# A change to a kernel

A Trainium2 kernel in Tile for eight cores. Each change is traced through the code before it is run; then its result is given, and at the end why.

## The inputs

From the reference program:

~~~python
kernel_name = 'mk_flamingo_gated_d1_seqx_r4_35ea8f'
~~~

The reference program's inputs, by name, type and shape, before any split over the cores:

~~~text
x: bfloat16 [2, 512, 1024]
ctx_4096: bfloat16 [2, 1024, 1024]
g_xattn: bfloat16 [1]
g_ffn: bfloat16 [1]
L0_xattn_x1_scale: bfloat16 [1]
L0_xattn_x1_zp: bfloat16 [1]
L0_xattn_x2_scale: bfloat16 [1]
L0_xattn_x2_zp: bfloat16 [1]
L0_ffn_W: bfloat16 [1024, 1024]
L0_ffn_b: bfloat16 [1024]
L0_ffn_A: bfloat16 [8, 16, 1024]
L0_ffn_B: bfloat16 [8, 1024, 16]
L0_ffn_router_W: bfloat16 [8, 1024]
L0_ffn_router_b: bfloat16 [8]
~~~

## The kernel

This version passes the check below.

~~~python
from concourse import mybir, bass
from concourse.libnrt import logical_to_physical_core_id, get_dma_mask_from_physical, PhysicalAddress
ET = mybir.EngineType
ALU = mybir.AluOpType
AF = mybir.ActivationFunctionType
BF = mybir.dt.bfloat16
HF = mybir.dt.float16
F32 = mybir.dt.float32
AX = mybir.AxisListType
def input_shard_spec():
    return {
        "x": ("core_a", ("core_b", "hbm"), None),
        "ctx_4096": ("core_a", None, "hbm"),
        "L0_ffn_W": (("hbm", "core_a", "core_b"), None),
        "L0_ffn_b": ("hbm",),
        "L0_ffn_B": (None, "hbm", None),
    }
class Arm:
    def __init__(self, arm):
        base = arm.logical - arm.logical % 8
        self.me = arm.logical % 8
        self.phys = [logical_to_physical_core_id(base + r) for r in range(8)]
        self.pas = [PhysicalAddress.from_phys(p) for p in self.phys]
    def mask(self, a, b):
        return get_dma_mask_from_physical(self.phys[a], self.phys[b])
    def send(self, cc, dst, src, sem, r, mask=None, **kw):
        m = self.mask(self.me, r) if mask is None else mask
        cc.remote_dma(dst, src, remote_sem=sem, pid=self.pas[r].pnc, routing_id=self.pas[r].rid, dma_engine_mask=m, **kw)
    def send8(self, cc, dst, src, sem, r, **kw):
        far = 0
        for o in (2, 4, 6):
            m = self.mask(self.me, self.me ^ o)
            if bin(m).count("1") <= 8:
                far |= m
        m = self.mask(self.me, r)
        if bin(m).count("1") > 8 and bin(m & ~far).count("1") >= 8:
            m &= ~far
        m = sum([1 << i for i in range(16) if m >> i & 1][:8])
        self.send(cc, dst, src, sem, r, mask=m, **kw)
    def eng(self, a, b):
        return bin(self.mask(a, b)).count("1")
def kernel(tc, ins, outs):
    nc = tc.nc
    x, ctx, W, Am, Bm = ins["x"], ins["ctx_4096"], ins["L0_ffn_W"], ins["L0_ffn_A"], ins["L0_ffn_B"]
    rW, rb, fb = ins["L0_ffn_router_W"], ins["L0_ffn_router_b"], ins["L0_ffn_b"]
    out = outs[0]
    V, S, G, P = nc.vector, nc.scalar, nc.gpsimd, nc.tensor
    with tc.sbuf_pool(name="sb", bufs=1) as sb, \
            tc.psum_pool(name="pacc", bufs=3) as pacc, \
            tc.psum_pool(name="ptp", bufs=4) as ptp, \
            tc.psum_pool(name="psm", bufs=1) as psm:
        x_sb = sb.tile([128, 2, 512], BF, name="x_sb")
        c_sb = sb.tile([128, 8, 512], BF, name="c_sb")
        w_sb = sb.tile([128, 1024], BF, name="w_sb")
        a_sb = sb.tile([128, 2, 512], BF, name="a_sb")
        b_sb = sb.tile([128, 8, 4, 16], BF, name="b_sb")
        rw_sb = sb.tile([8, 2, 512], BF, name="rw_sb")
        fb_sb = sb.tile([128, 512], BF, name="fb_sb")
        sc16 = sb.tile([128, 6], BF, name="sc16")
        rb16 = sb.tile([128, 8], BF, name="rb16")
        cv = ctx[0, :, :].rearrange("(k p) n -> p k n", p=128)
        def bc(k, n):
            return ins[k][:].rearrange("(o k) -> o k", o=1).to_broadcast([128, n])
        def sld(eng, i, k):
            eng.dma_start(out=sc16[:, i:i + 1], in_=bc(k, 1))
        def T(shape, dt, name):
            return sb.tile(shape, dt, name=name)
        ones_b = T([128, 128], BF, "ones_b")
        idf, idb = T([128, 128], HF, "idf"), T([128, 128], BF, "idb")
        ones = T([128, 512], HF, "ones")
        tmp1 = T([128, 512], F32, "tmp1")
        ind, mk, nhalf = T([128, 8], F32, "ind"), T([128, 2, 2, 2], F32, "mk"), T([128, 2], F32, "nhalf")
        xo, qTo, qTm = T([128, 512], BF, "xo"), T([128, 8, 128], HF, "qTo"), T([128, 8, 128], HF, "qTm")
        st, stm, stt = T([128, 3, 2], F32, "st"), T([128, 2, 2], F32, "stm"), T([128, 2, 2], F32, "stt")
        yTm, tTm = T([128, 2, 4, 128], BF, "yTm"), T([128, 2, 128], BF, "tTm")
        nwm = T([128, 1], F32, "nwm")
        wc, wjk = T([128, 1024], BF, "wc"), T([128, 1024], BF, "wjk")
        ac, asum, nam = T([128, 512], BF, "ac"), T([128, 1], F32, "asum"), T([128, 1], F32, "nam")
        rwr = T([128, 8, 8], BF, "rwr")
        ajk = T([128, 2, 512], BF, "ajk")
        lg, lgm, rv, ov = T([128, 2, 8], F32, "lg"), T([128, 4, 8], F32, "lgm"), T([128, 2, 4, 2, 512], BF, "rv"), T([128, 2, 512], BF, "ov")
        sc, th, inv2, zb = T([128, 6], F32, "sc"), T([128, 2], F32, "th"), T([128, 1], F32, "inv2"), T([128, 2], F32, "zb")
        nzb, gs, cg, s1q = T([128, 1], F32, "nzb"), T([128, 1], F32, "gs"), T([128, 1], F32, "cg"), T([128, 2], F32, "s1q")
        st1, mv, vs, aa = T([128, 12], F32, "st1"), T([128, 2], F32, "mv"), T([128, 1], F32, "vs"), T([128, 1], F32, "aa")
        nm1, bb, q1 = T([128, 1], F32, "nm1"), T([128, 1], F32, "bb"), T([128, 1024], HF, "q1")
        wT, qc = T([128, 2, 4, 4, 128], BF, "wT"), T([128, 8, 512], HF, "qc")
        xp, corr = T([128, 2, 512], F32, "xp"), T([128, 2], F32, "corr")
        x2, sqj, yTo = T([128, 2, 512], BF, "x2"), T([128, 512], BF, "sqj"), T([128, 2, 4, 128], BF, "yTo")
        aT, bT, b2, rwT = T([128, 4, 128], BF, "aT"), T([128, 512], BF, "bT"), T([128, 4, 128], BF, "b2"), T([128, 4, 8], BF, "rwT")
        ssq, va = T([128, 2], F32, "ssq"), T([128, 2], F32, "va")
        rstd, am, R8, mks = T([128, 2], F32, "rstd"), T([128, 2], F32, "am"), T([128, 2, 8], HF, "R8"), T([128, 2], F32, "mks")
        tTo, tTs0, tTs = T([128, 2, 128], BF, "tTo"), T([128, 2, 128], BF, "tTs0"), T([128, 2, 128], BF, "tTs")
        fbt, x2b, thr = T([128, 512], BF, "fbt"), T([128, 2, 512], BF, "x2b"), T([128, 2], F32, "thr")
        ls, nmx, ex, sm1 = T([128, 8], F32, "ls"), T([128, 1], F32, "nmx"), T([128, 8], F32, "ex"), T([128, 1], F32, "sm1")
        ri, exs, rsel, dm = T([128, 1], F32, "ri"), T([128, 8], F32, "exs"), T([128, 1], F32, "rsel"), T([128, 1], F32, "dm")
        def f2(ap):
            return ap.rearrange("p a b -> p (a b)")
        with tc.manual_schedule():
            nc.sync.dma_start(out=x_sb[:, 0, :], in_=x[0, :, 0:512])
            nc.sync.dma_start(out=x_sb[:, 1, :], in_=x[0, :, 512:1024])
            V.memset(dm[:], 0.0)
            S.activation(out=dm[:], in_=dm[:], func=AF.Tanh)
            V.memset(ones[:], 1.0)
            G.memset(ones_b[:], 1.0)
            sld(nc.sync, 0, "L0_xattn_x1_scale")
            sld(nc.sync, 2, "L0_xattn_x2_scale")
            nc.sync.dma_start(out=c_sb[:, 0:2, :], in_=cv[:, 0:2, :])
            sld(nc.sync, 3, "L0_xattn_x2_zp")
            sld(nc.sync, 1, "L0_xattn_x1_zp")
            nc.sync.dma_start(out=c_sb[:, 2:4, :], in_=cv[:, 2:4, :])
            nc.sync.dma_start(out=c_sb[:, 4:6, :], in_=cv[:, 4:6, :])
            nc.sync.dma_start(out=c_sb[:, 6:8, :], in_=cv[:, 6:8, :])
            sld(nc.sync, 4, "g_xattn")
            sld(nc.sync, 5, "g_ffn")
            pid_s = nc.sync.partition_id()
            h_s = pid_s % 2
            pid_a = nc.scalar.partition_id()
            pid_v = nc.vector.partition_id()
            G.dma_start(out=w_sb[:], in_=W[:, :])
            G.memset(idf[:], 0.0)
            G.affine_select(out=idf[:], in_=idf[:], compare_op=ALU.not_equal, fill=1.0, base=0, pattern=[[-1, 128]], channel_multiplier=1)
            V.tensor_copy(out=idb[:], in_=idf[:])
            G.memset(nhalf[:], -0.5)
            G.memset(ind[:], 2.0)
            G.affine_select(out=ind[:], in_=ind[:], compare_op=ALU.is_ge, fill=0.0, base=0, pattern=[[-16, 8]], channel_multiplier=1)
            G.affine_select(out=ind[:], in_=ind[:], compare_op=ALU.is_ge, fill=0.0, base=15, pattern=[[16, 8]], channel_multiplier=-1)
            with tc.collective(replica_groups=[list(range(8))], shared_outs=[wT[:], xo[:], qTm[:], stm[:], yTm[:], tTm[:], lgm[:], rv[:]], sems=18) as cc:
                s_x, s_q, s_st, s_y, s_t, s_lg, s_o, s_w = cc.sems[0], cc.sems[1], cc.sems[2], cc.sems[3:5], cc.sems[5], cc.sems[6], cc.sems[7:15], cc.sems[15:17]
                s_l = cc.sems[17]
                def sends(f):
                    for arm in tc.SwitchCoreId([ET.Pool], n=128):
                        f(Arm(arm))
                sm = psm.tile([128, 512], F32, name="sm")
                def warm(n):
                    for i in range(n):
                        P.matmul(out=sm[:, 384:512], lhsT=ones[:, 0:128], rhs=ones[:, 0:128], start=True, stop=True)
                warm(54)
                V.bn_stats(out=st1[:, 0:6], in_=x_sb[:, 0, :])
                V.bn_stats(out=st1[:, 6:12], in_=x_sb[:, 1, :])
                G.tensor_tensor(out=s1q[:, 0:1], in0=sc16[:, 0:1], in1=sc16[:, 0:1], op=ALU.mult)
                G.tensor_scalar(out=s1q[:, 1:2], in0=s1q[:, 0:1], scalar1=1e-5, scalar2=None, op0=ALU.mult)
                V.bn_aggr(out=mv[:], in_=st1[:])
                V.reciprocal(out=inv2[:], in_=sc16[:, 2:3])
                V.tensor_scalar(out=vs[:], in0=mv[:, 1:2], scalar1=s1q[:, 0:1], scalar2=s1q[:, 1:2], op0=ALU.mult, op1=ALU.add)
                V.tensor_scalar(out=zb[:, 1:2], in0=sc16[:, 3:4], scalar1=1024.0, scalar2=None, op0=ALU.add)
                G.tensor_tensor(out=aa[:], in0=vs[:], in1=nhalf[:, 0:1], op=ALU.pow)
                V.tensor_scalar(out=nm1[:], in0=mv[:, 0:1], scalar1=-1.0, scalar2=None, op0=ALU.mult)
                V.tensor_scalar(out=zb[:, 0:1], in0=sc16[:, 1:2], scalar1=1024.0, scalar2=None, op0=ALU.add)
                S.activation(out=wjk[:], in_=w_sb[:], func=AF.Copy, scale=-1.0 / 1024, accum_out=nwm[:])
                V.tensor_copy(out=sc[:, 0:4], in_=sc16[:, 0:4])
                V.tensor_scalar(out=nzb[:], in0=zb[:, 0:1], scalar1=-1.0, scalar2=None, op0=ALU.mult)
                def c1(eng, k):
                    if eng is S:
                        S.activation(out=qc[:, k:k + 2, :], in_=c_sb[:, k:k + 2, :], func=AF.Identity, bias=zb[:, 1:2], scale=inv2[:])
                    else:
                        V.tensor_scalar(out=qc[:, k:k + 2, :], in0=c_sb[:, k:k + 2, :], scalar1=inv2[:], scalar2=zb[:, 1:2], op0=ALU.mult, op1=ALU.add)
                def c2(k):
                    V.tensor_scalar(out=qc[:, k:k + 2, :], in0=qc[:, k:k + 2, :], scalar1=1024.0, scalar2=1279.0, op0=ALU.max, op1=ALU.min)
                c1(S, 0)
                V.tensor_scalar(out=wc[:], in0=w_sb[:], scalar1=nwm[:], scalar2=None, op0=ALU.add)
                tpw = ptp.tile([128, 8, 128], BF, name="tp")
                for k in range(8):
                    P.transpose(out=tpw[:, k, :], in_=wc[:, k * 128:(k + 1) * 128], identity=idb[:])
                def w_ev(i):
                    off = (pid_a % 2) * 4 if i == 0 else 4 - (pid_a % 2) * 4
                    S.activation(out=wT[:, i, bass.ds(pid_a // 2, 1), :, :].rearrange("p o k n -> p (o k n)"), in_=f2(tpw[:, bass.ds(off, 4), :]), func=AF.Copy)
                def w_send(i, block):
                    def f(A):
                        v = wT[:, i, A.me // 2, :, :].rearrange("p k n -> p (k n)")
                        for d in (4, 6, 2):
                            A.send8(cc, v, v, s_w[i], A.me ^ d, local_sem=s_l)
                        cc.wait_inc(s_l, 24, acquire_for_writing=[v], block_collective=block)
                    sends(f)
                w_ev(0)
                w_send(0, False)
                tph = []
                hs = [slice(i * 512, (i + 1) * 512) for i in range(2)]
                V.scalar_tensor_tensor(out=bb[:], in0=nm1[:], scalar=aa[:], in1=zb[:, 0:1], op0=ALU.mult, op1=ALU.add)
                V.tensor_scalar(out=q1[:], in0=f2(x_sb[:]), scalar1=aa[:], scalar2=bb[:], op0=ALU.mult, op1=ALU.add)
                for i in range(2):
                    V.tensor_scalar(out=q1[:, hs[i]], in0=q1[:, hs[i]], scalar1=1024.0, scalar2=1279.0, op0=ALU.max, op1=ALU.min)
                    tp = ptp.tile([128, 8, 128], HF, name="tp")
                    for k in range(4):
                        P.transpose(out=tp[:, k, :], in_=q1[:, (4 * i + k) * 128:(4 * i + k + 1) * 128], identity=idf[:])
                    tph.append(tp)
                c1(S, 2)
                c2(0)
                V.tensor_scalar(out=qTo[:, 0:4, :], in0=tph[0][:, 0:4, :], scalar1=zb[:, 0:1], scalar2=None, op0=ALU.subtract)
                S.activation(out=qTo[:, 4:8, :], in_=tph[1][:, 0:4, :], func=AF.Identity, bias=nzb[:])
                def q_send(A):
                    A.send(cc, f2(qTm[:]), f2(qTo[:]), s_q, A.me ^ 1)
                    A.send(cc, xo[:], x_sb[:, 1 - A.me % 2, :], s_x, A.me ^ 1)
                sends(q_send)
                S.activation(out=rw_sb[:, 0, 0:1], in_=qTo[0:8, 7, 127:128], func=AF.Copy)
                nc.sync.dma_start(out=rw_sb[:, 0, :], in_=rW[:, bass.ds(h_s * 512, 512)])
                nc.sync.dma_start(out=rw_sb[:, 1, :], in_=rW[:, bass.ds(512 - h_s * 512, 512)])
                av = Am[:, :, :].rearrange("e r d -> (e r) d")
                nc.sync.dma_start(out=a_sb[:, 0, :], in_=av[:, bass.ds(h_s * 512, 512)])
                nc.sync.dma_start(out=a_sb[:, 1, :], in_=av[:, bass.ds(512 - h_s * 512, 512)])
                nc.sync.dma_start(out=b_sb[:].rearrange("p e j r -> p e (j r)"), in_=Bm[:, :, :].rearrange("e (p j) r -> p e (j r)", j=4))
                nc.sync.dma_start(out=fb_sb[:], in_=bc("L0_ffn_b", 512))
                nc.sync.dma_start(out=rb16[:], in_=bc("L0_ffn_router_b", 8))
                S.activation(out=th[:], in_=sc16[:, 4:6], func=AF.Tanh)
                G.memset(mk[:], 1.0 / 332.0)
                for t in range(2):
                    sg, b0 = (128, 0) if t == 0 else (-128, 128)
                    m4 = mk[:, :, :, t]
                    G.affine_select(out=m4, in_=m4, compare_op=ALU.is_ge, fill=0.0, base=b0 - 179, pattern=[[256, 2], [sg, 2]], channel_multiplier=1)
                    G.affine_select(out=m4, in_=m4, compare_op=ALU.is_ge, fill=0.0, base=510 - b0, pattern=[[-256, 2], [-sg, 2]], channel_multiplier=-1)
                c2(2)
                S.activation(out=qc[:, 6, :], in_=c_sb[:, 6, :], func=AF.Identity, bias=zb[:, 1:2], scale=inv2[:])
                c1(V, 4)
                V.tensor_scalar(out=qc[:, 7, :], in0=c_sb[:, 7, :], scalar1=inv2[:], scalar2=zb[:, 1:2], op0=ALU.mult, op1=ALU.add)
                c2(4)
                c2(6)
                w_ev(1)
                w_send(1, True)
                V.tensor_scalar(out=gs[:], in0=sc[:, 0:1], scalar1=sc[:, 2:3], scalar2=th[:, 0:1], op0=ALU.mult, op1=ALU.mult)
                V.tensor_scalar(out=cg[:], in0=gs[:], scalar1=zb[:, 1:2], scalar2=-1.0, op0=ALU.mult, op1=ALU.mult)
                hv = pid_v % 2
                acc = [pacc.tile([128, 512], F32, name="acc") for _ in range(2)]
                def g1_rows(t, qT):
                    for k in range(8):
                        P.matmul(out=sm[:, t:t + 1], lhsT=qT[:, k, :], rhs=ones[:, 0:1], start=(k == 0), stop=(k == 7))
                    V.tensor_scalar(out=corr[:, t:t + 1], in0=sm[:, t:t + 1], scalar1=cg[:], scalar2=None, op0=ALU.mult)
                    xs = xo[:]
                    if t == 0:
                        xs = x_sb[:, bass.ds(hv, 1), :].rearrange("p o n -> p (o n)")
                    V.tensor_scalar(out=xp[:, t, :], in0=xs, scalar1=corr[:, t:t + 1], scalar2=None, op0=ALU.add)
                def g1(t, qT, ks):
                    for k in ks:
                        P.matmul(out=acc[t][:], lhsT=qT[:, k, :], rhs=qc[:, k, :], start=(k == 0), stop=(k == 7))
                G.tensor_copy(out=b2[:].rearrange("p j (e r) -> p e j r", r=16), in_=b_sb[:])
                def x2_ev(t):
                    V.scalar_tensor_tensor(out=x2[:, t, :], in0=acc[t][:], scalar=gs[:], in1=xp[:, t, :], op0=ALU.mult, op1=ALU.add, accum_out=st[:, t, 0:1])
                def x2_sq(t):
                    S.activation(out=sqj[:], in_=x2[:, t, :], func=AF.Square, accum_out=st[:, t, 1:2])
                def x2_tr(t):
                    tp = ptp.tile([128, 8, 128], BF, name="tp")
                    for c in range(4):
                        P.transpose(out=tp[:, c, :], in_=x2[:, t, c * 128:(c + 1) * 128], identity=idb[:])
                    return tp
                def x2_tev(t, tp):
                    V.tensor_copy(out=yTo[:, t, :, :], in_=tp[:, 0:4, :])
                def x2_send(A):
                    A.send(cc, f2(stm[:]), f2(st[:, 1:3, :]), s_st, A.me ^ 1)
                    for t in range(2):
                        A.send(cc, f2(yTm[:, 1 - t, :, :]), f2(yTo[:, t, :, :]), s_y[1 - t], A.me ^ 1)
                acc2 = [None, None]
                def g2(t, yT, i, start):
                    for c in range(4):
                        P.matmul(out=acc2[t][:], lhsT=yT[:, t, c, :], rhs=wT[:, i, :, c, :], start=(start and c == 0), stop=False)
                g1(0, qTo, range(0, 4))
                g1_rows(0, qTo)
                g1(0, qTo, range(4, 8))
                x2_ev(0)
                cc.wait_inc(s_q, 16, acquire=[qTm[:]])
                cc.wait_inc(s_x, 16, acquire=[xo[:]])
                g1(1, qTm, range(0, 4))
                g1_rows(1, qTm)
                x2_sq(0)
                S.activation(out=st[:, 2, :], in_=st[:, 0, :], func=AF.Copy)
                S.activation(out=f2(ajk[:]), in_=f2(a_sb[:]), func=AF.Copy, accum_out=asum[:])
                V.tensor_scalar(out=mks[:], in0=mk[:].rearrange("p a b t -> p (a b) t")[:, bass.ds(pid_v % 4, 1), :].rearrange("p o t -> p (o t)"), scalar1=-32.0, scalar2=None, op0=ALU.mult)
                g1(1, qTm, range(4, 8))
                x2_ev(1)
                tpx0 = x2_tr(0)
                tpr = ptp.tile([128, 8, 128], BF, name="tp")
                for c in range(8):
                    P.transpose(out=tpr[:, 0, c * 8:(c + 1) * 8], in_=rw_sb[:, c // 4, (c % 4) * 128:(c % 4 + 1) * 128], identity=idb[0:8, 0:8])
                tpx1 = x2_tr(1)
                x2_sq(1)
                S.activation(out=f2(rwr[:]), in_=tpr[:, 0, 0:64], func=AF.Copy)
                x2_tev(0, tpx0)
                V.tensor_scalar(out=nam[:], in0=asum[:], scalar1=1.0 / 1024, scalar2=None, op0=ALU.mult)
                V.tensor_scalar(out=ac[:], in0=a_sb[:, 0, :], scalar1=nam[:], scalar2=None, op0=ALU.subtract)
                x2_tev(1, tpx1)
                sends(x2_send)
                for c in range(8):
                    P.matmul(out=sm[:, 40:48], lhsT=ones_b[:, 0:128], rhs=rwr[:, c, :], start=(c == 0), stop=(c == 7))
                tpa = ptp.tile([128, 8, 128], BF, name="tp")
                for k in range(4):
                    P.transpose(out=tpa[:, k, :], in_=ac[:, k * 128:(k + 1) * 128], identity=idb[:])
                S.activation(out=aT[:], in_=tpa[:, 0:4, :], func=AF.Copy)
                tpb = ptp.tile([128, 8, 128], BF, name="tp")
                for j in range(4):
                    P.transpose(out=tpb[:, j, :], in_=b2[:, j, :], identity=idb[:])
                V.scalar_tensor_tensor(out=rwT[:], in0=sm[:, 40:48].rearrange("p (o e) -> p o e", o=1).to_broadcast([128, 4, 8]), scalar=-1.0 / 1024, in1=rwr[:, 0:4, :], op0=ALU.mult, op1=ALU.add)
                cc.wait_inc(s_st, 16, acquire=[stm[:]])
                V.tensor_tensor(out=stt[:], in0=st[:, 0:2, :], in1=stm[:], op=ALU.add)
                V.tensor_tensor(out=ssq[:], in0=stt[:, :, 0], in1=stt[:, :, 0], op=ALU.mult)
                V.scalar_tensor_tensor(out=ssq[:], in0=ssq[:], scalar=-1.0 / 1024, in1=stt[:, :, 1], op0=ALU.mult, op1=ALU.add)
                V.tensor_scalar(out=va[:], in0=ssq[:], scalar1=0.0, scalar2=1024 * 1e-5, op0=ALU.max, op1=ALU.add)
                G.tensor_tensor(out=rstd[:], in0=va[:], in1=nhalf[:], op=ALU.pow)
                for t in range(2):
                    for c in range(4):
                        P.matmul(out=sm[:, 16 + t * 8:24 + t * 8], lhsT=yTo[:, t, c, :], rhs=rwT[:, c, :], start=(c == 0), stop=(c == 3))
                pt = ptp.tile([128, 512], F32, name="tp")
                for c in range(4):
                    P.matmul(out=pt[:, 0:256], lhsT=aT[:, c, :], rhs=yTo[:, :, c, :], start=(c == 0), stop=(c == 3))
                acc2[0] = pacc.tile([128, 512], F32, name="acc")
                acc2[1] = pacc.tile([128, 512], F32, name="acc")
                cc.wait_inc(s_w[0], 24, acquire=[wT[:, 0, :, :, :]])
                g2(0, yTo, 0, True)
                for t in range(2):
                    V.tensor_scalar(out=R8[:, t, :], in0=sm[:, 16 + t * 8:24 + t * 8], scalar1=rstd[:, t:t + 1], scalar2=mks[:, t:t + 1], op0=ALU.mult, op1=ALU.mult)
                for t in range(2):
                    P.matmul(out=sm[:, 32:40], lhsT=ones[:, 0:128], rhs=R8[:, t, :], start=(t == 0), stop=(t == 1))
                g2(1, yTo, 0, True)
                V.tensor_scalar(out=thr[:], in0=rstd[:], scalar1=th[:, 1:2], scalar2=32.0, op0=ALU.mult, op1=ALU.mult)
                V.tensor_copy(out=lg[:, 0, :], in_=sm[:, 32:40])
                V.tensor_tensor(out=lgm[:, 3, :], in0=lg[:, 0, :], in1=rb16[:], op=ALU.subtract)
                S.activation(out=f2(tTo[:]), in_=pt[:, 0:256], func=AF.Copy)
                S.activation(out=fbt[:], in_=fb_sb[:], func=AF.Copy, scale=th[:, 1:2])
                S.activation(out=bT[:].rearrange("q (p j) -> q j p", j=4), in_=tpb[:, 0:4, :], func=AF.Copy)
                def lg_send(A):
                    left, tr = 0xffff, []
                    for d in (2, 3, 1):
                        r = A.me ^ d
                        m = A.mask(A.me, r) & left
                        m = sum(b for b in [b for b in (1 << i for i in range(16)) if m & b][:4])
                        left &= ~m
                        tr.append(bass.RemoteDMATransfer(dma_engine_mask=m, src=lg[:, 0, :], dsts=[bass.Dst(lgm[:, d - 1, :], rid=A.pas[r].rid, pnc=A.pas[r].pnc, write_sem=s_lg.sem)]))
                    cc.remote_dma_fused(tr)
                    A.send(cc, f2(tTm[:]), f2(tTo[:]), s_t, A.me ^ 1)
                sends(lg_send)
                for t in range(2):
                    G.tensor_tensor(out=x2b[:, t, :], in0=x2[:, t, :], in1=fbt[:], op=ALU.add)
                cc.wait_inc(s_w[1], 24, acquire=[wT[:, 1, :, :, :]])
                cc.wait_inc(s_y[0], 16, acquire=[yTm[:, 0, :, :]])
                g2(0, yTm, 1, False)
                cc.wait_inc(s_y[1], 16, acquire=[yTm[:, 1, :, :]])
                g2(1, yTm, 1, False)
                cc.wait_inc(s_t, 16, acquire=[tTm[:]])
                cc.wait_inc(s_lg, 12, acquire=[lgm[:]])
                V.tensor_reduce(out=ls[:], in_=lgm[:].rearrange("p s e -> p e s"), axis=AX.X, op=ALU.add)
                V.tensor_reduce(out=nmx[:], in_=ls[:], axis=AX.X, op=ALU.min)
                S.activation(out=ex[:], in_=ls[:], func=AF.Exp, bias=nmx[:], scale=-1.0, accum_out=sm1[:])
                for t in range(2):
                    V.tensor_tensor(out=tTs0[:, t, :], in0=tTo[:, t, :], in1=tTm[:, 1 - t, :], op=ALU.add)
                V.scalar_tensor_tensor(out=exs[:], in0=ex[:], scalar=1.0, in1=ind[:], op0=ALU.mult, op1=ALU.mult, accum_out=rsel[:])
                V.reciprocal(out=ri[:], in_=sm1[:])
                V.tensor_scalar(out=tTs[:], in0=tTs0[:], scalar1=rsel[:], scalar2=ri[:], op0=ALU.mult, op1=ALU.mult)
                def o_send(A):
                    if A.me != 0:
                        for t in range(2):
                            p, i = A.me // 2, (A.me % 2) ^ t
                            A.send(cc, rv[:, t, p, i, :], ov[:, t, :], s_o[t * 4 + p], 0)
                for t in range(2):
                    P.matmul(out=acc2[t][:], lhsT=tTs[:, t, :], rhs=bT[:], start=False, stop=True)
                for t in range(2):
                    V.scalar_tensor_tensor(out=ov[:, t, :], in0=acc2[t][:], scalar=thr[:, t:t + 1], in1=x2b[:, t, :], op0=ALU.mult, op1=ALU.add)
                sends(o_send)
                for arm in tc.SwitchCoreId([ET.Pool, ET.SP], n=256):
                    A = Arm(arm)
                    if A.me == 0:
                        def own(t):
                            o1 = (131072 if t else 0)
                            nc.sync.dma_start(out=bass.AP(out, o1, [[1024, 128], [1, 512]]), in_=ov[:, t, :])
                        own(0)
                        for t, p in ((0, 0), (0, 2), (0, 1), (9, 0), (1, 0), (0, 3), (1, 2), (1, 1), (1, 3)):
                            if t == 9:
                                own(1)
                                continue
                            n = sum(A.eng(r, 0) for r in (2 * p, 2 * p + 1) if r)
                            o0 = p * 262144 + t * 512
                            o1 = 131072 + (512 if t == 0 else -512)
                            if p == 0:
                                cc.wait_inc(s_o[t * 4 + p], n, acquire=[rv[:, t, 0, 1 - t, :]])
                                nc.sync.dma_start(out=bass.AP(out, 512 if t else 131584, [[1024, 128], [1, 512]]), in_=rv[:, t, 0, 1 - t, :])
                                continue
                            cc.wait_inc(s_o[t * 4 + p], n, acquire=[rv[:, t, p, :, :]])
                            if p >= 2:
                                for i in range(2):
                                    nc.sync.dma_start(out=bass.AP(out, o0 + i * o1, [[1024, 128], [1, 512]]), in_=rv[:, t, p, i, :])
                            else:
                                nc.sync.dma_start(out=bass.AP(out, o0, [[1024, 128], [o1, 2], [1, 512]]), in_=rv[:, t, p, :, :])
~~~

## The check

Each version is built for the chip and then run in the instruction-level simulator with its race detector on. The run must end, and the outputs must be finite and agree with the reference within bounds. A version can fail by a data race, a semaphore race, a deadlock, NaN or inf, wrong values, a read of memory that it has not written, or a refusal by the build. The simulator fills memory that was never written with NaN and refuses most reads of bytes that still belong to an earlier tile. Tile gives a tile its slot at its first write; tiles of one tag take their slots in the order in which the code first writes them, while other ready work may be reordered; a deadlock over slots is found when the kernel is built. The race detector takes semaphore waits and drains, with what follows from them, as order. Queue order serves between TensorE's matmuls and transposes, except in the row-tile case below; on another engine it does not order a compute instruction's write after an earlier compute instruction's read, whatever the distance. It also counts as data races, when nothing orders them, two engines on one PSUM bank and 32-partition quadrant, reads included; two matmuls from different row tiles of one tiling mode into one bank and quadrant; and two Pool instructions in which different Q7 cores both read or both write the same 16 partitions, the cores being counted from each operand's start partition. A wait on an engine's compute instruction covers its earlier compute instructions. Most reads of SBUF or PSUM bytes last written under another tensor's name are refused, padding included.

## Change 1, to the kernel above

~~~diff
--- before.py
+++ after.py
@@ -52,9 +52,9 @@
         x_sb = sb.tile([128, 2, 512], BF, name="x_sb")
         c_sb = sb.tile([128, 8, 512], BF, name="c_sb")
         w_sb = sb.tile([128, 1024], BF, name="w_sb")
-        a_sb = sb.tile([128, 2, 512], BF, name="a_sb")
+        a_sb = sb.tile([128, 1024], BF, name="a_sb")
         b_sb = sb.tile([128, 8, 4, 16], BF, name="b_sb")
-        rw_sb = sb.tile([8, 2, 512], BF, name="rw_sb")
+        rw_sb = sb.tile([8, 1024], BF, name="rw_sb")
         fb_sb = sb.tile([128, 512], BF, name="fb_sb")
         sc16 = sb.tile([128, 6], BF, name="sc16")
         rb16 = sb.tile([128, 8], BF, name="rb16")
@@ -69,16 +69,16 @@
         idf, idb = T([128, 128], HF, "idf"), T([128, 128], BF, "idb")
         ones = T([128, 512], HF, "ones")
         tmp1 = T([128, 512], F32, "tmp1")
-        ind, mk, nhalf = T([128, 8], F32, "ind"), T([128, 2, 2, 2], F32, "mk"), T([128, 2], F32, "nhalf")
+        ind, mk, nhalf = T([128, 8], F32, "ind"), T([128, 2, 2, 2], F32, "mk"), T([128, 4], F32, "nhalf")
         xo, qTo, qTm = T([128, 512], BF, "xo"), T([128, 8, 128], HF, "qTo"), T([128, 8, 128], HF, "qTm")
-        st, stm, stt = T([128, 3, 2], F32, "st"), T([128, 2, 2], F32, "stm"), T([128, 2, 2], F32, "stt")
+        st, stt = T([128, 9, 10], F32, "st"), T([128, 4, 10], F32, "stt")
         yTm, tTm = T([128, 2, 4, 128], BF, "yTm"), T([128, 2, 128], BF, "tTm")
         nwm = T([128, 1], F32, "nwm")
         wc, wjk = T([128, 1024], BF, "wc"), T([128, 1024], BF, "wjk")
         ac, asum, nam = T([128, 512], BF, "ac"), T([128, 1], F32, "asum"), T([128, 1], F32, "nam")
         rwr = T([128, 8, 8], BF, "rwr")
-        ajk = T([128, 2, 512], BF, "ajk")
-        lg, lgm, rv, ov = T([128, 2, 8], F32, "lg"), T([128, 4, 8], F32, "lgm"), T([128, 2, 4, 2, 512], BF, "rv"), T([128, 2, 512], BF, "ov")
+        ajk = T([128, 1024], BF, "ajk")
+        rv, ov = T([128, 2, 4, 2, 512], BF, "rv"), T([128, 2, 512], BF, "ov")
         sc, th, inv2, zb = T([128, 6], F32, "sc"), T([128, 2], F32, "th"), T([128, 1], F32, "inv2"), T([128, 2], F32, "zb")
         nzb, gs, cg, s1q = T([128, 1], F32, "nzb"), T([128, 1], F32, "gs"), T([128, 1], F32, "cg"), T([128, 2], F32, "s1q")
         st1, mv, vs, aa = T([128, 12], F32, "st1"), T([128, 2], F32, "mv"), T([128, 1], F32, "vs"), T([128, 1], F32, "aa")
@@ -87,8 +87,8 @@
         xp, corr = T([128, 2, 512], F32, "xp"), T([128, 2], F32, "corr")
         x2, sqj, yTo = T([128, 2, 512], BF, "x2"), T([128, 512], BF, "sqj"), T([128, 2, 4, 128], BF, "yTo")
         aT, bT, b2, rwT = T([128, 4, 128], BF, "aT"), T([128, 512], BF, "bT"), T([128, 4, 128], BF, "b2"), T([128, 4, 8], BF, "rwT")
-        ssq, va = T([128, 2], F32, "ssq"), T([128, 2], F32, "va")
-        rstd, am, R8, mks = T([128, 2], F32, "rstd"), T([128, 2], F32, "am"), T([128, 2, 8], HF, "R8"), T([128, 2], F32, "mks")
+        ssq, va, rlm = T([128, 4], F32, "ssq"), T([128, 4], F32, "va"), T([128, 4, 8], F32, "rlm")
+        rstd, R8, mks = T([128, 4], F32, "rstd"), T([128, 4, 8], HF, "R8"), T([128, 4], F32, "mks")
         tTo, tTs0, tTs = T([128, 2, 128], BF, "tTo"), T([128, 2, 128], BF, "tTs0"), T([128, 2, 128], BF, "tTs")
         fbt, x2b, thr = T([128, 512], BF, "fbt"), T([128, 2, 512], BF, "x2b"), T([128, 2], F32, "thr")
         ls, nmx, ex, sm1 = T([128, 8], F32, "ls"), T([128, 1], F32, "nmx"), T([128, 8], F32, "ex"), T([128, 1], F32, "sm1")
@@ -112,8 +112,11 @@
             nc.sync.dma_start(out=c_sb[:, 6:8, :], in_=cv[:, 6:8, :])
             sld(nc.sync, 4, "g_xattn")
             sld(nc.sync, 5, "g_ffn")
-            pid_s = nc.sync.partition_id()
-            h_s = pid_s % 2
+            nc.sync.dma_start(out=rw_sb[:], in_=rW[:, :])
+            nc.sync.dma_start(out=a_sb[:], in_=Am[:, :, :].rearrange("e r d -> (e r) d"))
+            nc.sync.dma_start(out=b_sb[:].rearrange("p e j r -> p e (j r)"), in_=Bm[:, :, :].rearrange("e (p j) r -> p e (j r)", j=4))
+            nc.sync.dma_start(out=fb_sb[:], in_=bc("L0_ffn_b", 512))
+            nc.sync.dma_start(out=rb16[:], in_=bc("L0_ffn_router_b", 8))
             pid_a = nc.scalar.partition_id()
             pid_v = nc.vector.partition_id()
             G.dma_start(out=w_sb[:], in_=W[:, :])
@@ -124,9 +127,8 @@
             G.memset(ind[:], 2.0)
             G.affine_select(out=ind[:], in_=ind[:], compare_op=ALU.is_ge, fill=0.0, base=0, pattern=[[-16, 8]], channel_multiplier=1)
             G.affine_select(out=ind[:], in_=ind[:], compare_op=ALU.is_ge, fill=0.0, base=15, pattern=[[16, 8]], channel_multiplier=-1)
-            with tc.collective(replica_groups=[list(range(8))], shared_outs=[wT[:], xo[:], qTm[:], stm[:], yTm[:], tTm[:], lgm[:], rv[:]], sems=18) as cc:
-                s_x, s_q, s_st, s_y, s_t, s_lg, s_o, s_w = cc.sems[0], cc.sems[1], cc.sems[2], cc.sems[3:5], cc.sems[5], cc.sems[6], cc.sems[7:15], cc.sems[15:17]
-                s_l = cc.sems[17]
+            with tc.collective(replica_groups=[list(range(8))], shared_outs=[wT[:], xo[:], qTm[:], st[:], yTm[:], tTm[:], rv[:]], sems=17) as cc:
+                s_x, s_q, s_st, s_y, s_t, s_l, s_o, s_w = cc.sems[0], cc.sems[1], cc.sems[2], cc.sems[3:5], cc.sems[5], cc.sems[6], cc.sems[7:15], cc.sems[15:17]
                 def sends(f):
                     for arm in tc.SwitchCoreId([ET.Pool], n=128):
                         f(Arm(arm))
@@ -141,14 +143,12 @@
                 G.tensor_scalar(out=s1q[:, 1:2], in0=s1q[:, 0:1], scalar1=1e-5, scalar2=None, op0=ALU.mult)
                 V.bn_aggr(out=mv[:], in_=st1[:])
                 V.reciprocal(out=inv2[:], in_=sc16[:, 2:3])
+                V.tensor_scalar(out=nm1[:], in0=mv[:, 0:1], scalar1=-1.0, scalar2=None, op0=ALU.mult)
                 V.tensor_scalar(out=vs[:], in0=mv[:, 1:2], scalar1=s1q[:, 0:1], scalar2=s1q[:, 1:2], op0=ALU.mult, op1=ALU.add)
                 V.tensor_scalar(out=zb[:, 1:2], in0=sc16[:, 3:4], scalar1=1024.0, scalar2=None, op0=ALU.add)
                 G.tensor_tensor(out=aa[:], in0=vs[:], in1=nhalf[:, 0:1], op=ALU.pow)
-                V.tensor_scalar(out=nm1[:], in0=mv[:, 0:1], scalar1=-1.0, scalar2=None, op0=ALU.mult)
                 V.tensor_scalar(out=zb[:, 0:1], in0=sc16[:, 1:2], scalar1=1024.0, scalar2=None, op0=ALU.add)
                 S.activation(out=wjk[:], in_=w_sb[:], func=AF.Copy, scale=-1.0 / 1024, accum_out=nwm[:])
-                V.tensor_copy(out=sc[:, 0:4], in_=sc16[:, 0:4])
-                V.tensor_scalar(out=nzb[:], in0=zb[:, 0:1], scalar1=-1.0, scalar2=None, op0=ALU.mult)
                 def c1(eng, k):
                     if eng is S:
                         S.activation(out=qc[:, k:k + 2, :], in_=c_sb[:, k:k + 2, :], func=AF.Identity, bias=zb[:, 1:2], scale=inv2[:])
@@ -161,18 +161,6 @@
                 tpw = ptp.tile([128, 8, 128], BF, name="tp")
                 for k in range(8):
                     P.transpose(out=tpw[:, k, :], in_=wc[:, k * 128:(k + 1) * 128], identity=idb[:])
-                def w_ev(i):
-                    off = (pid_a % 2) * 4 if i == 0 else 4 - (pid_a % 2) * 4
-                    S.activation(out=wT[:, i, bass.ds(pid_a // 2, 1), :, :].rearrange("p o k n -> p (o k n)"), in_=f2(tpw[:, bass.ds(off, 4), :]), func=AF.Copy)
-                def w_send(i, block):
-                    def f(A):
-                        v = wT[:, i, A.me // 2, :, :].rearrange("p k n -> p (k n)")
-                        for d in (4, 6, 2):
-                            A.send8(cc, v, v, s_w[i], A.me ^ d, local_sem=s_l)
-                        cc.wait_inc(s_l, 24, acquire_for_writing=[v], block_collective=block)
-                    sends(f)
-                w_ev(0)
-                w_send(0, False)
                 tph = []
                 hs = [slice(i * 512, (i + 1) * 512) for i in range(2)]
                 V.scalar_tensor_tensor(out=bb[:], in0=nm1[:], scalar=aa[:], in1=zb[:, 0:1], op0=ALU.mult, op1=ALU.add)
@@ -185,22 +173,28 @@
                     tph.append(tp)
                 c1(S, 2)
                 c2(0)
+                V.tensor_copy(out=sc[:, 0:4], in_=sc16[:, 0:4])
+                V.tensor_scalar(out=nzb[:], in0=zb[:, 0:1], scalar1=-1.0, scalar2=None, op0=ALU.mult)
                 V.tensor_scalar(out=qTo[:, 0:4, :], in0=tph[0][:, 0:4, :], scalar1=zb[:, 0:1], scalar2=None, op0=ALU.subtract)
                 S.activation(out=qTo[:, 4:8, :], in_=tph[1][:, 0:4, :], func=AF.Identity, bias=nzb[:])
                 def q_send(A):
                     A.send(cc, f2(qTm[:]), f2(qTo[:]), s_q, A.me ^ 1)
                     A.send(cc, xo[:], x_sb[:, 1 - A.me % 2, :], s_x, A.me ^ 1)
                 sends(q_send)
-                S.activation(out=rw_sb[:, 0, 0:1], in_=qTo[0:8, 7, 127:128], func=AF.Copy)
-                nc.sync.dma_start(out=rw_sb[:, 0, :], in_=rW[:, bass.ds(h_s * 512, 512)])
-                nc.sync.dma_start(out=rw_sb[:, 1, :], in_=rW[:, bass.ds(512 - h_s * 512, 512)])
-                av = Am[:, :, :].rearrange("e r d -> (e r) d")
-                nc.sync.dma_start(out=a_sb[:, 0, :], in_=av[:, bass.ds(h_s * 512, 512)])
-                nc.sync.dma_start(out=a_sb[:, 1, :], in_=av[:, bass.ds(512 - h_s * 512, 512)])
-                nc.sync.dma_start(out=b_sb[:].rearrange("p e j r -> p e (j r)"), in_=Bm[:, :, :].rearrange("e (p j) r -> p e (j r)", j=4))
-                nc.sync.dma_start(out=fb_sb[:], in_=bc("L0_ffn_b", 512))
-                nc.sync.dma_start(out=rb16[:], in_=bc("L0_ffn_router_b", 8))
                 S.activation(out=th[:], in_=sc16[:, 4:6], func=AF.Tanh)
+                def w_ev(i):
+                    off = (pid_a % 2) * 4 if i == 0 else 4 - (pid_a % 2) * 4
+                    S.activation(out=wT[:, i, bass.ds(pid_a // 2, 1), :, :].rearrange("p o k n -> p (o k n)"), in_=f2(tpw[:, bass.ds(off, 4), :]), func=AF.Copy)
+                def w_send(A):
+                    for i in range(2):
+                        v = wT[:, i, A.me // 2, :, :].rearrange("p k n -> p (k n)")
+                        for d in (4, 6, 2):
+                            A.send8(cc, v, v, s_w[i], A.me ^ d, local_sem=s_l)
+                        cc.wait_inc(s_l, 24, acquire_for_writing=[v])
+                for i in range(2):
+                    w_ev(i)
+                sends(w_send)
+                S.activation(out=ajk[:], in_=a_sb[:], func=AF.Copy, scale=-1.0 / 1024, accum_out=nam[:])
                 G.memset(mk[:], 1.0 / 332.0)
                 for t in range(2):
                     sg, b0 = (128, 0) if t == 0 else (-128, 128)
@@ -208,13 +202,10 @@
                     G.affine_select(out=m4, in_=m4, compare_op=ALU.is_ge, fill=0.0, base=b0 - 179, pattern=[[256, 2], [sg, 2]], channel_multiplier=1)
                     G.affine_select(out=m4, in_=m4, compare_op=ALU.is_ge, fill=0.0, base=510 - b0, pattern=[[-256, 2], [-sg, 2]], channel_multiplier=-1)
                 c2(2)
-                S.activation(out=qc[:, 6, :], in_=c_sb[:, 6, :], func=AF.Identity, bias=zb[:, 1:2], scale=inv2[:])
                 c1(V, 4)
-                V.tensor_scalar(out=qc[:, 7, :], in0=c_sb[:, 7, :], scalar1=inv2[:], scalar2=zb[:, 1:2], op0=ALU.mult, op1=ALU.add)
+                c1(V, 6)
                 c2(4)
                 c2(6)
-                w_ev(1)
-                w_send(1, True)
                 V.tensor_scalar(out=gs[:], in0=sc[:, 0:1], scalar1=sc[:, 2:3], scalar2=th[:, 0:1], op0=ALU.mult, op1=ALU.mult)
                 V.tensor_scalar(out=cg[:], in0=gs[:], scalar1=zb[:, 1:2], scalar2=-1.0, op0=ALU.mult, op1=ALU.mult)
                 hv = pid_v % 2
@@ -240,100 +231,111 @@
                     for c in range(4):
                         P.transpose(out=tp[:, c, :], in_=x2[:, t, c * 128:(c + 1) * 128], identity=idb[:])
                     return tp
-                def x2_tev(t, tp):
-                    V.tensor_copy(out=yTo[:, t, :, :], in_=tp[:, 0:4, :])
-                def x2_send(A):
-                    A.send(cc, f2(stm[:]), f2(st[:, 1:3, :]), s_st, A.me ^ 1)
-                    for t in range(2):
-                        A.send(cc, f2(yTm[:, 1 - t, :, :]), f2(yTo[:, t, :, :]), s_y[1 - t], A.me ^ 1)
+                def x2_send(t):
+                    def f(A):
+                        A.send(cc, f2(yTm[:, 1 - t, :, :]), f2(yTo[:, t, :, :]), s_y[1 - t], A.me ^ 1, local_sem=s_l)
+                        cc.wait_inc(s_l, 16, acquire_for_writing=[yTo[:, t, :, :]])
+                    sends(f)
+                def st_send(A):
+                    left, tr = 0xffff, []
+                    for d in (2, 3, 1):
+                        r = A.me ^ d
+                        m = A.mask(A.me, r) & left
+                        m = sum(b for b in [b for b in (1 << i for i in range(16)) if m & b][:4])
+                        left &= ~m
+                        o = d % 2
+                        k = {2: 3, 1: 5, 3: 7}[d]
+                        tr.append(bass.RemoteDMATransfer(dma_engine_mask=m, src=f2(st[:, o:o + 2, :]), dsts=[bass.Dst(f2(st[:, k:k + 2, :]), rid=A.pas[r].rid, pnc=A.pas[r].pnc, write_sem=s_st.sem)]))
+                    cc.remote_dma_fused(tr, local_sem=s_l)
+                    cc.wait_inc(s_l, 12, acquire_for_writing=[st[:, 0:3, :]], block_collective=True)
                 acc2 = [None, None]
                 def g2(t, yT, i, start):
                     for c in range(4):
                         P.matmul(out=acc2[t][:], lhsT=yT[:, t, c, :], rhs=wT[:, i, :, c, :], start=(start and c == 0), stop=False)
                 g1(0, qTo, range(0, 4))
                 g1_rows(0, qTo)
+                tpr = ptp.tile([128, 8, 128], BF, name="tp")
+                for c in range(8):
+                    P.transpose(out=tpr[:, 0, c * 8:(c + 1) * 8], in_=rw_sb[:, c * 128:(c + 1) * 128], identity=idb[0:8, 0:8])
+                S.activation(out=f2(rwr[:]), in_=tpr[:, 0, 0:64], func=AF.Copy)
                 g1(0, qTo, range(4, 8))
                 x2_ev(0)
                 cc.wait_inc(s_q, 16, acquire=[qTm[:]])
                 cc.wait_inc(s_x, 16, acquire=[xo[:]])
                 g1(1, qTm, range(0, 4))
+                for c in range(8):
+                    P.matmul(out=sm[:, 40:48], lhsT=ones_b[:, 0:128], rhs=rwr[:, c, :], start=(c == 0), stop=(c == 7))
                 g1_rows(1, qTm)
                 x2_sq(0)
-                S.activation(out=st[:, 2, :], in_=st[:, 0, :], func=AF.Copy)
-                S.activation(out=f2(ajk[:]), in_=f2(a_sb[:]), func=AF.Copy, accum_out=asum[:])
-                V.tensor_scalar(out=mks[:], in0=mk[:].rearrange("p a b t -> p (a b) t")[:, bass.ds(pid_v % 4, 1), :].rearrange("p o t -> p (o t)"), scalar1=-32.0, scalar2=None, op0=ALU.mult)
+                S.activation(out=st[:, 2, 0:2], in_=st[:, 0, 0:2], func=AF.Copy)
+                V.tensor_scalar(out=ac[:], in0=a_sb[:, bass.ds(hv * 512, 512)], scalar1=nam[:], scalar2=None, op0=ALU.add)
+                V.scalar_tensor_tensor(out=rwT[:], in0=sm[:, 40:48].rearrange("p (o e) -> p o e", o=1).to_broadcast([128, 4, 8]), scalar=-1.0 / 1024, in1=rwr[:, bass.ds(hv * 4, 4), :], op0=ALU.mult, op1=ALU.add)
+                for j in range(2):
+                    V.tensor_scalar(out=mks[:, 2 * j:2 * j + 2], in0=mk[:].rearrange("p a b t -> p (a b) t")[:, bass.ds((pid_v + 2 * j) % 4, 1), :].rearrange("p o t -> p (o t)"), scalar1=-32.0, scalar2=None, op0=ALU.mult)
                 g1(1, qTm, range(4, 8))
                 x2_ev(1)
                 tpx0 = x2_tr(0)
-                tpr = ptp.tile([128, 8, 128], BF, name="tp")
-                for c in range(8):
-                    P.transpose(out=tpr[:, 0, c * 8:(c + 1) * 8], in_=rw_sb[:, c // 4, (c % 4) * 128:(c % 4 + 1) * 128], identity=idb[0:8, 0:8])
-                tpx1 = x2_tr(1)
-                x2_sq(1)
-                S.activation(out=f2(rwr[:]), in_=tpr[:, 0, 0:64], func=AF.Copy)
-                x2_tev(0, tpx0)
-                V.tensor_scalar(out=nam[:], in0=asum[:], scalar1=1.0 / 1024, scalar2=None, op0=ALU.mult)
-                V.tensor_scalar(out=ac[:], in0=a_sb[:, 0, :], scalar1=nam[:], scalar2=None, op0=ALU.subtract)
-                x2_tev(1, tpx1)
-                sends(x2_send)
-                for c in range(8):
-                    P.matmul(out=sm[:, 40:48], lhsT=ones_b[:, 0:128], rhs=rwr[:, c, :], start=(c == 0), stop=(c == 7))
                 tpa = ptp.tile([128, 8, 128], BF, name="tp")
                 for k in range(4):
                     P.transpose(out=tpa[:, k, :], in_=ac[:, k * 128:(k + 1) * 128], identity=idb[:])
-                S.activation(out=aT[:], in_=tpa[:, 0:4, :], func=AF.Copy)
                 tpb = ptp.tile([128, 8, 128], BF, name="tp")
                 for j in range(4):
                     P.transpose(out=tpb[:, j, :], in_=b2[:, j, :], identity=idb[:])
-                V.scalar_tensor_tensor(out=rwT[:], in0=sm[:, 40:48].rearrange("p (o e) -> p o e", o=1).to_broadcast([128, 4, 8]), scalar=-1.0 / 1024, in1=rwr[:, 0:4, :], op0=ALU.mult, op1=ALU.add)
-                cc.wait_inc(s_st, 16, acquire=[stm[:]])
-                V.tensor_tensor(out=stt[:], in0=st[:, 0:2, :], in1=stm[:], op=ALU.add)
+                S.activation(out=yTo[:, 0, :, :], in_=tpx0[:, 0:4, :], func=AF.Copy)
+                x2_send(0)
+                V.tensor_copy(out=aT[:], in_=tpa[:, 0:4, :])
+                tpx1 = x2_tr(1)
+                x2_sq(1)
+                V.tensor_copy(out=yTo[:, 1, :, :], in_=tpx1[:, 0:4, :])
+                x2_send(1)
+                acc2[0] = pacc.tile([128, 512], F32, name="acc")
+                acc2[1] = pacc.tile([128, 512], F32, name="acc")
+                cc.wait_inc(s_w[0], 24, acquire=[wT[:, 0, :, :, :]])
+                cc.wait_inc(s_w[1], 24, acquire=[wT[:, 1, :, :, :]])
+                def g2c(t, yT, i, c, start=False):
+                    P.matmul(out=acc2[t][:], lhsT=yT[:, t, c, :], rhs=wT[:, i, :, c, :], start=start, stop=False)
+                for c in range(2):
+                    g2c(0, yTo, 0, c, c == 0)
+                for t in range(2):
+                    for c in range(4):
+                        P.matmul(out=sm[:, 16 + t * 8:24 + t * 8], lhsT=yTo[:, t, c, :], rhs=rwT[:, c, :], start=(c == 0), stop=(c == 3))
+                V.tensor_copy(out=st[:, 0:2, 2:10], in_=sm[:, 16:32].rearrange("p (t e) -> p t e", e=8))
+                V.tensor_copy(out=st[:, 2, 2:10], in_=sm[:, 16:24])
+                sends(st_send)
+                pt = ptp.tile([128, 512], F32, name="tp")
+                for c in range(4):
+                    P.matmul(out=pt[:, 0:256], lhsT=aT[:, c, :], rhs=yTo[:, :, c, :], start=(c == 0), stop=(c == 3))
+                for c in range(2, 4):
+                    g2c(0, yTo, 0, c)
+                S.activation(out=f2(tTo[:]), in_=pt[:, 0:256], func=AF.Copy)
+                S.activation(out=fbt[:], in_=fb_sb[:], func=AF.Copy, scale=th[:, 1:2])
+                S.activation(out=bT[:].rearrange("q (p j) -> q j p", j=4), in_=tpb[:, 0:4, :], func=AF.Copy)
+                g2(1, yTo, 0, True)
+                cc.wait_inc(s_st, 12, acquire=[st[:, 3:9, :]])
+                V.tensor_tensor(out=stt[:, 0:2, :], in0=st[:, 0:2, :], in1=st[:, 5:7, :], op=ALU.add)
+                V.tensor_tensor(out=stt[:, 2:4, :], in0=st[:, 3:5, :], in1=st[:, 7:9, :], op=ALU.add)
                 V.tensor_tensor(out=ssq[:], in0=stt[:, :, 0], in1=stt[:, :, 0], op=ALU.mult)
                 V.scalar_tensor_tensor(out=ssq[:], in0=ssq[:], scalar=-1.0 / 1024, in1=stt[:, :, 1], op0=ALU.mult, op1=ALU.add)
                 V.tensor_scalar(out=va[:], in0=ssq[:], scalar1=0.0, scalar2=1024 * 1e-5, op0=ALU.max, op1=ALU.add)
                 G.tensor_tensor(out=rstd[:], in0=va[:], in1=nhalf[:], op=ALU.pow)
-                for t in range(2):
-                    for c in range(4):
-                        P.matmul(out=sm[:, 16 + t * 8:24 + t * 8], lhsT=yTo[:, t, c, :], rhs=rwT[:, c, :], start=(c == 0), stop=(c == 3))
-                pt = ptp.tile([128, 512], F32, name="tp")
-                for c in range(4):
-                    P.matmul(out=pt[:, 0:256], lhsT=aT[:, c, :], rhs=yTo[:, :, c, :], start=(c == 0), stop=(c == 3))
-                acc2[0] = pacc.tile([128, 512], F32, name="acc")
-                acc2[1] = pacc.tile([128, 512], F32, name="acc")
-                cc.wait_inc(s_w[0], 24, acquire=[wT[:, 0, :, :, :]])
-                g2(0, yTo, 0, True)
-                for t in range(2):
-                    V.tensor_scalar(out=R8[:, t, :], in0=sm[:, 16 + t * 8:24 + t * 8], scalar1=rstd[:, t:t + 1], scalar2=mks[:, t:t + 1], op0=ALU.mult, op1=ALU.mult)
-                for t in range(2):
-                    P.matmul(out=sm[:, 32:40], lhsT=ones[:, 0:128], rhs=R8[:, t, :], start=(t == 0), stop=(t == 1))
-                g2(1, yTo, 0, True)
-                V.tensor_scalar(out=thr[:], in0=rstd[:], scalar1=th[:, 1:2], scalar2=32.0, op0=ALU.mult, op1=ALU.mult)
-                V.tensor_copy(out=lg[:, 0, :], in_=sm[:, 32:40])
-                V.tensor_tensor(out=lgm[:, 3, :], in0=lg[:, 0, :], in1=rb16[:], op=ALU.subtract)
-                S.activation(out=f2(tTo[:]), in_=pt[:, 0:256], func=AF.Copy)
-                S.activation(out=fbt[:], in_=fb_sb[:], func=AF.Copy, scale=th[:, 1:2])
-                S.activation(out=bT[:].rearrange("q (p j) -> q j p", j=4), in_=tpb[:, 0:4, :], func=AF.Copy)
-                def lg_send(A):
-                    left, tr = 0xffff, []
-                    for d in (2, 3, 1):
-                        r = A.me ^ d
-                        m = A.mask(A.me, r) & left
-                        m = sum(b for b in [b for b in (1 << i for i in range(16)) if m & b][:4])
-                        left &= ~m
-                        tr.append(bass.RemoteDMATransfer(dma_engine_mask=m, src=lg[:, 0, :], dsts=[bass.Dst(lgm[:, d - 1, :], rid=A.pas[r].rid, pnc=A.pas[r].pnc, write_sem=s_lg.sem)]))
-                    cc.remote_dma_fused(tr)
+                def b8(v):
+                    return v.rearrange("p (k o) -> p k o", o=1).to_broadcast([128, 4, 8])
+                V.tensor_tensor(out=rlm[:], in0=stt[:, :, 2:10], in1=b8(mks[:]), op=ALU.mult)
+                V.tensor_tensor(out=R8[:], in0=rlm[:], in1=b8(rstd[:]), op=ALU.mult)
+                V.tensor_scalar(out=thr[:], in0=rstd[:, 0:2], scalar1=th[:, 1:2], scalar2=32.0, op0=ALU.mult, op1=ALU.mult)
+                def t_send(A):
                     A.send(cc, f2(tTm[:]), f2(tTo[:]), s_t, A.me ^ 1)
-                sends(lg_send)
+                sends(t_send)
                 for t in range(2):
                     G.tensor_tensor(out=x2b[:, t, :], in0=x2[:, t, :], in1=fbt[:], op=ALU.add)
-                cc.wait_inc(s_w[1], 24, acquire=[wT[:, 1, :, :, :]])
                 cc.wait_inc(s_y[0], 16, acquire=[yTm[:, 0, :, :]])
                 g2(0, yTm, 1, False)
+                for k in range(4):
+                    P.matmul(out=sm[:, 32:40], lhsT=ones[:, 0:128], rhs=R8[:, k, :], start=(k == 0), stop=(k == 3))
                 cc.wait_inc(s_y[1], 16, acquire=[yTm[:, 1, :, :]])
                 g2(1, yTm, 1, False)
                 cc.wait_inc(s_t, 16, acquire=[tTm[:]])
-                cc.wait_inc(s_lg, 12, acquire=[lgm[:]])
-                V.tensor_reduce(out=ls[:], in_=lgm[:].rearrange("p s e -> p e s"), axis=AX.X, op=ALU.add)
+                V.tensor_tensor(out=ls[:], in0=sm[:, 32:40], in1=rb16[:], op=ALU.subtract)
                 V.tensor_reduce(out=nmx[:], in_=ls[:], axis=AX.X, op=ALU.min)
                 S.activation(out=ex[:], in_=ls[:], func=AF.Exp, bias=nmx[:], scale=-1.0, accum_out=sm1[:])
                 for t in range(2):
~~~

### Trace

Step 1. The diff, hunk by hunk.
- `a_sb` and `rw_sb` become flat 1024-column tiles.
- `nhalf`, `ssq`, `va`, `rstd` and `mks` widen to 4 columns, and `R8` to 4 rows. `rlm` is new. `st` becomes [128,9,10] and `stt` [128,4,10]. `stm`, `lg`, `lgm` and `am` go.
- The late SP loads move ahead of the collective, and the parity-dependent loads and `pid_s` go.
- `shared_outs` gains `st` and loses `stm` and `lgm`. `sems` is 17, with `s_l` at index 6.
- `nm1`, `sc` and `nzb` move. The first weight send moves behind `q_send`, and the second moves up to follow it.
- `nam` comes from a scaled ScalarE accumulation. `c1(V, 6)` replaces two half conversions.
- `x2_send` splits per tile with `local_sem`. `st_send` is new and fused. The router transposes and sums move earlier.
- Logits are now summed locally over four tiles; `lg_send` becomes `t_send`.

Step 2. Leftover names. The removed names include `stm`, `lg`, `lgm`, `s_lg`, `am`, `h_s`, `pid_s` and `x2_tev`. No printed line still uses one. The highest semaphore index is 16, from `cc.sems[15:17]`, and 17 exist.

Step 3. Are the moved scalars written before use? `nzb` now follows `c2(0)` but precedes `S.activation(out=qTo[:, 4:8, :], ... bias=nzb[:])`, and `zb[:, 0:1]` is written earlier. `sc` precedes `gs`. `nm1` needs only `mv`. `qc` planes: 0-1 and 2-3 on ScalarE, 4-5 and 6-7 on VectorE, each followed by its `c2`. All eight are covered.

Step 4. Does the natural column order still select the right half? Formerly plane 0 held half `h_s`. Now `ac` reads `a_sb[:, bass.ds(hv * 512, 512)]`, and `rwT` reads `rwr[:, bass.ds(hv * 4, 4), :]`. For core 0 that is columns 0-511 and chunks 0-3; for core 5, columns 512-1023 and chunks 4-7. `hv` is defined before both. `nam` is the sum of a·(-1/1024), so adding it equals the old subtraction of the mean. The mean for `rwT` still sums all eight chunks.

Step 5. Slots of tag `tp`, four of them, in order of first write: tpw, the two q tiles and tpr, then on freed slots tpx0, tpa, tpb, tpx1 and pt. tpx0, tpa and tpb between them need the two `qTo` reads and both `w_ev` reads, queued well before. tpx1 needs the `rwr` copy, which ScalarE does before `x2_sq(0)`. pt needs the `yTo[:, 0]` evacuation, which does not depend on pt. tpb is held until `bT`, and nothing later asks for its slot. `pacc`: the first acc2 takes the third slot, and the second reuses acc[0]'s after `x2_ev(0)`. No cycle; banks are 3+4+1 = 8.

Step 6. Could a `start` in `sm` destroy an open sum? The PSUM page of the Trainium skill says the first matmul of a group clears the written bits of the whole bank in its quadrants. In `sm` the order is, after the groups of `warm(54)`, column 0, columns 40:48, column 1, 16:24, 24:32, 32:40, and each group ends before the next begins. One interrupted group is `g2c(0, ...)`: c = 0, 1, then logits in `sm` and `pt`, then c = 2, 3. It lives in acc2[0]'s own bank, and no other start hits that bank, so its sum survives. VectorE reads between groups share `sm`'s bank with TensorE, and Tile orders same-bank accesses of two engines.

Step 7. Is every sent byte of `st` written? Rows 0 and 1: column 0 by `x2_ev`, column 1 by `x2_sq`, 2:10 by the copy of `sm[:, 16:32]`. Row 2: columns 0:2 by ScalarE after `x2_sq(0)`, and 2:10 from `sm[:, 16:24]`. Complete before `sends(st_send)`.

Step 8. Do the three destinations collide? d=2 sends rows 0:2 to 3:5, d=1 rows 1:3 to 5:7, d=3 rows 1:3 to 7:9. They are disjoint, and disjoint from local rows 0:3. Does tile order agree? The pair partner holds the tiles swapped, so its rows (1, 2) are tiles (1, 0), matching local (0, 1). Core me^2 sends (0, 1), core me^3 sends (1, 0), and `stt[:, 2:4]` adds 3:5 to 7:9, the same tiles. Three senders on four engines give 12, matching `cc.wait_inc(s_st, 12, ...)`; the engine selection is the one `lg_send` used.

Step 9. The mask for the other pair: core 1 takes (1+2)%4 = 3, core 3 takes 5%4 = 1, core 6 takes 8%4 = 0. These equal (me^2)%4. Values: logits·mks·rstd over four tiles, summed over 128 partitions by `ones`, cover the 512 tokens that four cores formerly combined. `ls` subtracts `rb16` once. The sign and the minimum feeding `Exp` are unchanged.

Step 10. Operand legality. `b8` gives [128,4,8] with zero step last, from SBUF. `ls` and `rwT` each take one PSUM input. `pow` on GpSimd uses 4-wide SBUF operands, and `nhalf` is filled whole. PSUM outputs of matmuls stay fp32 and transposes keep their input dtype. `R8` is fp16 like `ones`.

Step 11. Can `s_l` waits be met by other increments? On Pool: 3·8 then 24, again 24, then 16, 16, 12. Each wait stands in program order before the next send on `s_l`, and each batch's total equals its wait. The pair send uses 16 engines, as the passing `s_y` wait of 16 implies. If the builder defers these waits, the total of 92 still needs every increment. The default of `block_collective` and the handling of `local_sem` in the fused call are unseen.

Step 12. Cross-core hang? Pool's waits are for its own sends. `st_send` needs `yTo`, `rwT` and the PE logits, which follow waits on `s_q`, `s_x` and `s_w`. Those come from `q_send` and `w_send`, which wait for no partner product. `rstd` follows `st_send` on Pool, and nothing that `st_send` needs depends on `rstd`. No cycle.

Step 13. Early loads: each of `rw_sb`, `a_sb`, `b_sb`, `fb_sb` and `rb16` has a single writer, and its readers depend on that DMA. The removed ScalarE write of `rw_sb` only delayed the load.

Step 14. No fault was found. The riskiest new access is the exchange into `st` rows 3:9 beside local rows 0:3; `cc.wait_inc(s_st, 12, acquire=[st[:, 3:9, :]])` with disjoint k = 3, 5, 7 closes it. Residual doubt rests on unseen builder handling of the local semaphore. The forecast is a pass.

Verdict before the run: it passes the check (chance of passing: 80 in 100).

### Result

The version failed with a semaphore race.

~~~text
concourse.bass_interp.WorkerRaceCondition: Worker process crashed during simulation: 1 (exit code 1), 2 (exit code 1), 4 (exit code 1), 5 (exit code 1), 7 (exit code 1), 8 (exit code 1)
Worker 1 raised bass_rust.SemaphoreRace: PE (I-10188) waits for semaphore $107 collective_6_88 >= 48, which can be met by Pool (I-617) (incremented it to 8), Pool (I-618) (incremented it to 16), Pool (I-619) (incremented it to 24), Pool (I-621) (incremented it to 32), Pool (I-622) (incremented it to 40), Pool (I-623) (incremented it to 48) and also by Pool (I-622) (incremented it to 40), Pool (I-623) (incremented it to 48), Pool (I-1714) (incremented it to 64), Pool (I-1979) (incremented it to 80): on hardware the wait may pass after either.
(The other workers' errors are in this exception's `raised`, and on stderr.)
~~~

## Trying a fix

Worker 1's message: PE waits for $107 at 48. Pool I-617 to I-619 and I-621 to I-623 reach it, six additions of 8, as in `w_send`; but I-622, I-623, I-1714 and I-1979 also give 8+8+16+16 = 48. The last two match `x2_send(0)` and `x2_send(1)` on `s_l`. The PE wait likely comes from acquiring `wT` for `g2c` over slices named in `acquire_for_writing=[v]`. Step 11 took the declarations for executed waits. The change set this off by dropping the blocking second weight wait and giving the tile sends `local_sem=s_l`. A repair must complete the weight counts before Pool issues later sends. Blocking in `w_send` covers both batches; blocking in `x2_send` would come too late. No printed line rewrites `yTo` afterwards, and `st_send` already blocks.

~~~diff
--- before.py
+++ after.py
@@ -191,5 +191,5 @@
                         for d in (4, 6, 2):
                             A.send8(cc, v, v, s_w[i], A.me ^ d, local_sem=s_l)
-                        cc.wait_inc(s_l, 24, acquire_for_writing=[v])
+                        cc.wait_inc(s_l, 24, acquire_for_writing=[v], block_collective=True)
                 for i in range(2):
                     w_ev(i)
~~~

Pool now waits for 24, then 48, before any further send, so the second batch and the increments to 64, 80 and 92 are ordered after those that a wait for 24 or 48 counted. The waits need only this core's own sends, so no cross-core cycle arises. The remaining risk is a fault the first one hid, above all the local count of 12 of the fused `st_send`, or a consumer of the undelayed counts 64 and 80. A pass is more likely. Chance of passing: 77 in 100.

The patched version passed the check.

The run confirms that blocking both weight waits removes the race and that the local count of 12 in `st_send` holds; it was not run on a chip. It gives up overlap: Pool holds the second weight batch until 24, and later sends until 48. The first block may be more order than needed, since the first kernel passed with `w_send(0, False)`; no run tested it alone. A separate semaphore for the weight sends is another place to mend; so a repair need not complete the weight counts before Pool issues later sends, as was said before the run.

## Why change 1 failed

A wait for a count must be met only by the increments it counts, unless any other increment is ordered after the wait or after the counted ones. The first half comes from the message, the exception from the tools' settled rules. By default `cc.wait_inc` only declares a count, so in the failing version nothing held the two `yTo` sends back behind the weight sends.

In the first kernel only weight sends used `s_l`, and `w_send(1, True)` made Pool wait after the second batch. That PE's wait stems from the acquires of `wT` on `s_w[0]` and `s_w[1]` remains likely.

On a chip only the checker objects: an early pass lets PE read `wT` while this core's sends also read it, no printed line rewrites `wT` afterwards, and the peers' halves have their own `s_w` waits.

The trace in hindsight. Step 11 went wrong. It said "Each wait stands in program order before the next send on `s_l`" and took that for order, though a default `cc.wait_inc` executes nothing. Its fallback, "the total of 92 still needs every increment", is right as a sum (48+16+16+12) but tests only the last threshold. At 48, not the last, another subset reaches the number.

The print held the clues. The first kernel passed `block` as False and then True to `w_send`, so the argument changes something; the change drops it there and has `block_collective=True` only in the new `st_send`. The patched version puts it in `w_send`, for both batches. Listing subsets of 8, 8, 8, 8, 8, 8, 16, 16 that reach 48 would have shown the second way.

Step 12's "Pool's waits are for its own sends" leans on the same reading of declared counts as executed Pool waits; of the waits on `s_l` in the failing version, only the one in `st_send` is. Its conclusion that there is no cycle does not depend on that.

To carry over. When a change puts further sends on a local semaphore whose `cc.wait_inc` calls are not blocking, test every intermediate threshold, not just the final total, for a second subset of increments that can reach it. An increment ordered after the wait, or after the increments that the wait counts, can be left out of that test.
